# LoRA kernel: splitting the A weights before their transposes, sharing the A drains between two engines, interleaving the set-up with the first duo, and reading ids per duo

A Trainium2 kernel in raw Bass, reviewed for correctness before it was run.

## The reference

~~~python
import numpy as np
import jax
import jax.numpy as jnp
def _softmax(x, axis=-1):
    return jax.nn.softmax(x, axis=axis)
def _gelu(x):
    return jax.nn.gelu(x, approximate=True)
def _silu(x):
    return jax.nn.silu(x)
def _sigmoid(x):
    return jax.nn.sigmoid(x)
def _layernorm(x, axis=-1, eps=1e-05):
    m = jnp.mean(x, axis=axis, keepdims=True)
    v = jnp.var(x, axis=axis, keepdims=True)
    return (x - m) / jnp.sqrt(v + eps)
def _scatter_add(tgt, idx, src, axis=0):
    return tgt.at[idx].add(src)
def _segment_sum(src, seg, n):
    return jax.ops.segment_sum(src, seg, n)
kernel_name = 'mk_cond_resid_d1_seqx_r4_3d6235'
def setup_inputs(seed: int=0):
    np.random.seed(seed)
    _w = jnp.asarray
    def _rec_inputs():
        import jax
        import jax.numpy as jnp
        _rk = jax.random.key(seed)
        x = -0.000125 + 0.9999 * jax.random.normal(jax.random.fold_in(_rk, 1), (64, 64, 1024), jnp.float32)
        _lenS = 64 - jax.random.randint(jax.random.fold_in(_rk, 7), (64,), 0, max(1, 64 // 4) + 1, jnp.int32)
        _lenS2 = 64 - jax.random.randint(jax.random.fold_in(_rk, 8), (64,), 0, max(1, 64 // 4) + 1, jnp.int32)
        itok_B_3_7 = jax.random.randint(jax.random.fold_in(_rk, 11), (64,), 3, 8, jnp.int32)
        return (x, itok_B_3_7)
    x, itok_B_3_7 = _rec_inputs()
    def _L0_cond_setup():
        import jax, jax.numpy as jnp
        import numpy as np
        RANK = 16
        ALPHA = 16.0
        SCALING = ALPHA / RANK
        N_ADAPTERS = 8
        IN_F = 1024
        OUT_F = 1024
        BATCH = 4
        SEQ = 512
        key = jax.random.key(seed)
        kx, ka, kb, ki = jax.random.split(key, 4)
        x = jax.random.normal(kx, (BATCH, SEQ, IN_F), dtype=jnp.float32)
        A = jax.random.normal(ka, (N_ADAPTERS, OUT_F, RANK), dtype=jnp.float32) * 0.02
        B = jax.random.normal(kb, (N_ADAPTERS, RANK, IN_F), dtype=jnp.float32) * 0.02
        adapter_ids = jax.random.randint(ki, (BATCH,), 0, N_ADAPTERS, dtype=jnp.int32)
        return {'x': x, 'A': A, 'B': B, 'adapter_ids': adapter_ids}
    _L0_cond_all = _L0_cond_setup()
    _L0_cond_in = {k: v for k, v in _L0_cond_all.items() if k in ('A', 'B')}
    del _L0_cond_all
    return {'x': x, 'itok_B_3_7': itok_B_3_7, 'L0_cond_A': _L0_cond_in['A'], 'L0_cond_B': _L0_cond_in['B']}
def reference(x, itok_B_3_7, L0_cond_A, L0_cond_B):
    import jax
    import jax.numpy as jnp
    def _L0_cond_ref(x, A, B, adapter_ids):
        import jax, jax.numpy as jnp
        import numpy as np
        RANK = 16
        ALPHA = 16.0
        SCALING = ALPHA / RANK
        N_ADAPTERS = 8
        IN_F = 1024
        OUT_F = 1024
        BATCH = 4
        SEQ = 512
        B_sel = B[adapter_ids]
        A_sel = A[adapter_ids]
        Bx = jnp.einsum('bni,bri->bnr', x, B_sel)
        out = jnp.einsum('bnr,bor->bno', Bx, A_sel)
        return out * SCALING
    x = x + _L0_cond_ref(x, L0_cond_A, L0_cond_B, itok_B_3_7)
    return x
_drawn_inputs = setup_inputs
def setup_inputs(seed=0):
    import zlib
    import numpy as np
    out = dict(_drawn_inputs(seed))
    spreads = {}
    factors = {}
    for name, (base, spread) in spreads.items():
        noise = np.random.default_rng([zlib.crc32(name.encode()), seed]).standard_normal(out[name].shape)
        drawn = base * np.exp(spread * noise) if base else spread * noise
        out[name] = jnp.asarray(drawn.astype(out[name].dtype))
    for name, factor in factors.items():
        out[name] = (out[name] * factor).astype(out[name].dtype)
    return out
~~~

## The kernel before

This version passed the check below.

~~~python
from contextlib import ExitStack
import numpy as np
import concourse.bass as bass
from concourse import mybir
def lora_kernel(nc: bass.Bass, x: bass.AP, ids: bass.AP, a_in: bass.AP, b_in: bass.AP, out: bass.AP):
    F32, F32R, I32 = mybir.dt.float32, mybir.dt.float32r, mybir.dt.int32
    ALU = mybir.AluOpType
    SEQS, SEQ, D = x.shape
    ADAPTERS, RANK, _ = b_in.shape
    P = 128
    CHUNKS = D // P
    PER_TILE = P // SEQ
    DUOS = SEQS // (2 * PER_TILE)
    DUO_SEQS = 2 * PER_TILE
    GROUP = 8
    GROUPS = DUOS // GROUP
    BANK = 512
    HALF = CHUNKS // 2
    Q = D // P
    QUAD = 2 * RANK
    K_UP = 4 * RANK
    A_PIECE = 2
    B_UNITS = 2
    A_UNITS = ADAPTERS
    UP_SHARE = (0, 2, 3, 3)
    rows = x.rearrange("s t d -> (s t) d")
    out_rows = out.rearrange("s t d -> (s t) d")
    ctx = ExitStack()
    with ctx:
        def sb(name, shape, dt=F32):
            return ctx.enter_context(nc.sbuf_tensor(name, shape, dt))
        def pb(name, shape):
            return ctx.enter_context(nc.psum_tensor(name, shape, F32))
        def sem(name):
            return ctx.enter_context(nc.semaphore(name))
        x_ring = sb("x_ring", [P, GROUP * 2 * D])
        a_nat = sb("a_nat", [P, ADAPTERS, Q, RANK])
        a_rep = sb("a_rep", [P, ADAPTERS, Q, K_UP])
        b_nat = sb("b_nat", [ADAPTERS * RANK, D])
        id_row = sb("id_row", [1, SEQS + 2 * DUO_SEQS], I32)
        b_table = sb("b_table", [P, ADAPTERS * CHUNKS * RANK])
        a_high = [sb(f"a_high{i}", [K_UP, D], F32R) for i in range(2)]
        a_table = sb("a_table", [K_UP, ADAPTERS * D], F32R)
        rest_rows = sb("rest_rows", [K_UP, 1])
        ident = sb("ident", [P, P])
        x_t = [sb(f"x_t{i}", [P, CHUNKS, 2, P]) for i in range(2)]
        b_duo = [sb(f"b_duo{i}", [P, CHUNKS, 2, PER_TILE * QUAD]) for i in range(2)]
        bx_parts = [sb(f"bx_parts{i}", [K_UP, 2, PER_TILE, P], F32R) for i in range(2)]
        t_bank = [pb(f"t_bank{i}", [P, BANK]) for i in range(2)]
        bx_bank = [pb(f"bx_bank{i}", [P, BANK]) for i in range(2)]
        y_banks = [pb(f"y_banks{i}", [P, D]) for i in range(2)]
        ids_loaded = sem("ids_loaded")
        ids_padded = sem("ids_padded")
        a_loaded = sem("a_loaded")
        b_loaded = sem("b_loaded")
        a_repeated = sem("a_repeated")
        x_loaded = [sem(f"x_loaded{i}") for i in range(GROUP)]
        stored = [sem(f"stored{i}") for i in range(GROUP)]
        ident_steps = sem("ident_steps")
        rest_steps = sem("rest_steps")
        parts_zeroed = sem("parts_zeroed")
        t_filled = sem("t_filled")
        t_copied = sem("t_copied")
        b_gathered = sem("b_gathered")
        bx_done = sem("bx_done")
        high_done = sem("high_done")
        parts_done = sem("parts_done")
        a_high_done = sem("a_high_done")
        y_filled = sem("y_filled")
        y_drained = sem("y_drained")
        block = ctx.enter_context(nc.Block())
        def x_slot(slot):
            return x_ring[:, slot * 2 * D:(slot + 1) * 2 * D].rearrange("p (t d) -> p t d", t=2)
        def duo_rows(dram, duo):
            return dram[duo * 2 * P:(duo + 1) * 2 * P, :].rearrange("(t p) d -> p t d", p=P)
        def read_ids(engine, duo, duos):
            return nc.values_load_multi_w_load_instructions(
                id_row[0:1, bass.ds((duo + 1) * DUO_SEQS, duos * DUO_SEQS)], engines=[engine.engine],
                min_val=0, max_val=ADAPTERS - 1)[1]
        @block.sync
        def _(sp):
            sp.dma_start(id_row[:, DUO_SEQS:DUO_SEQS + SEQS], ids.rearrange("(o s) -> o s", o=1)).then_inc(ids_loaded, 16)
            sp.dma_start(b_nat[:, :], b_in.rearrange("a r i -> (a r) i")).then_inc(b_loaded, 16)
            sp.dma_start(x_slot(0), duo_rows(rows, 0)).then_inc(x_loaded[0], 16)
            sp.dma_start(a_nat[:, :, :, :].rearrange("p a q r -> p a (q r)"),
                         a_in.rearrange("a (p q) r -> p a (q r)", q=Q)).then_inc(a_loaded, 16)
            for duo in range(1, GROUP):
                sp.dma_start(x_slot(duo), duo_rows(rows, duo)).then_inc(x_loaded[duo], 16)
            for duo in range(DUOS):
                slot = duo % GROUP
                sp.wait_ge(y_drained, A_UNITS + 2 * (duo + 1))
                sp.dma_start(duo_rows(out_rows, duo), x_slot(slot)).then_inc(stored[slot], 16)
                nxt = duo - 1 + GROUP
                if duo >= 1 and nxt < DUOS:
                    sp.wait_ge(stored[nxt % GROUP], 16 * (nxt // GROUP))
                    sp.dma_start(x_slot(nxt % GROUP), duo_rows(rows, nxt)).then_inc(x_loaded[nxt % GROUP], 16)
            for slot in range(GROUP):
                sp.wait_ge(stored[slot], 16 * GROUPS)
        @block.gpsimd
        def _(pool):
            nc.gpsimd.memset(id_row[:, 0:DUO_SEQS], 0).then_inc(ids_padded, 1)
            nc.gpsimd.memset(id_row[:, DUO_SEQS + SEQS:], 0).then_inc(ids_padded, 1)
            nc.gpsimd.memset(ident[:, :], 0.0).then_inc(ident_steps, 1)
            nc.gpsimd.memset(rest_rows[:, :], -1.0).then_inc(rest_steps, 1)
            pool.wait_ge(ident_steps, 1)
            nc.gpsimd.affine_select(out=ident[:, :], in_=ident[:, :], compare_op=ALU.not_equal, fill=1.0,
                                    base=0, pattern=[[-1, P]], channel_multiplier=1).then_inc(ident_steps, 1)
            for step, (first, fill) in enumerate([(3 * RANK, 0.0), (2 * RANK, -1.0), (RANK, 0.0)]):
                pool.wait_ge(rest_steps, step + 1)
                nc.gpsimd.affine_select(out=rest_rows[:, :], in_=rest_rows[:, :], compare_op=ALU.is_ge, fill=fill,
                                        base=-first, pattern=[[0, 1]], channel_multiplier=1).then_inc(rest_steps, 1)
            for i in range(2):
                nc.gpsimd.memset(bx_parts[i][:, :, :, :].bitcast(F32), 0.0).then_inc(parts_zeroed, 1)
        @block.tensor
        def _(pe):
            pe.wait_ge(ident_steps, 2)
            pe.wait_ge(b_loaded, 16)
            for unit in range(B_UNITS):
                for c in range(HALF):
                    last = nc.tensor.transpose(t_bank[unit][:, c * P:(c + 1) * P],
                                               b_nat[:, (unit * HALF + c) * P:(unit * HALF + c + 1) * P], ident[:, :])
                last.then_inc(t_filled, 1)
            for a in range(A_UNITS):
                pe.wait_ge(a_repeated, a // A_PIECE + 1)
                if a >= 2:
                    pe.wait_ge(y_drained, a - 1)
                for q in range(Q):
                    last = nc.tensor.transpose(y_banks[a % 2][0:K_UP, q * P:(q + 1) * P], a_rep[:, a, q, :], ident[:, :])
                last.then_inc(y_filled, 1)
            def transpose_unit(g, u, v):
                half, tile = v // 2, v % 2
                n = B_UNITS + 4 * (GROUP * g + u) + v
                if v == 0:
                    pe.wait_ge(x_loaded[u], 16 * (g + 1))
                pe.wait_ge(t_copied, n - 1)
                for c in range(HALF):
                    at = (u * 2 + tile) * D + (half * HALF + c) * P
                    last = nc.tensor.transpose(t_bank[v % 2][:, c * P:(c + 1) * P], x_ring[:, at:at + P], ident[:, :])
                last.then_inc(t_filled, 1)
            def down(g, u, chunks):
                duo = GROUP * g + u
                for c in chunks:
                    if c == 0:
                        pe.wait_ge(b_gathered, duo + 1)
                    if c % HALF == 0:
                        pe.wait_ge(t_copied, B_UNITS + 4 * duo + 2 * (c // HALF + 1))
                    for tile in range(2):
                        last = nc.tensor.matmul(bx_bank[u % 2][64 * tile:64 * tile + PER_TILE * QUAD, 0:P],
                                                b_duo[u % 2][:, c, tile, :], x_t[u % 2][:, c, tile, :],
                                                start=(c == 0), stop=(c == CHUNKS - 1))
                if chunks[-1] == CHUNKS - 1:
                    last.then_inc(bx_done, 1)
            def up_steps(duo, parity, adapters):
                pe.wait_ge(parts_done, duo + 1)
                for tile in range(2):
                    pe.wait_ge(y_drained, A_UNITS + 2 * duo + tile - 1)
                    for s in range(PER_TILE):
                        for h in range(D // BANK):
                            last = nc.tensor.matmul(
                                y_banks[tile][:, h * BANK:(h + 1) * BANK], bx_parts[parity][:, tile, s, :],
                                a_table[:, bass.ds(adapters[tile * PER_TILE + s] * D + h * BANK, BANK)],
                                start=(s == 0), stop=(s == PER_TILE - 1))
                            if s == PER_TILE - 1 and h == D // BANK - 1:
                                last.then_inc(y_filled, 1)
                            yield
            def step(g, u, adapters, ahead=True, behind=True):
                up = up_steps(GROUP * g + u - 1, (u - 1) % 2, adapters) if behind else iter(())
                for v in range(4):
                    if ahead:
                        transpose_unit(g + (u + 1) // GROUP, (u + 1) % GROUP, v)
                    for _ in range(UP_SHARE[v]):
                        next(up, None)
                    down(g, u, [2 * v, 2 * v + 1])
                for _ in up:
                    pass
            for v in range(4):
                transpose_unit(0, 0, v)
            pe.wait_ge(ids_loaded, 16)
            pe.wait_ge(ids_padded, 2)
            with pe.Fori(0, GROUPS) as g:
                adapters = read_ids(pe, GROUP * g - 1, GROUP)
                for u in range(GROUP):
                    own = adapters[u * DUO_SEQS:(u + 1) * DUO_SEQS]
                    if u == 0:
                        with pe.If(g):
                            step(g, u, own)
                        with pe.Else():
                            step(g, u, own, behind=False)
                    elif u == GROUP - 1:
                        with pe.If(GROUPS - 1 - g):
                            step(g, u, own)
                        with pe.Else():
                            step(g, u, own, ahead=False)
                    else:
                        step(g, u, own)
            for _ in up_steps(DUOS - 1, (DUOS - 1) % 2, read_ids(pe, DUOS - 1, 1)):
                pass
        @block.scalar
        def _(act):
            for unit in range(B_UNITS):
                act.wait_ge(t_filled, unit + 1)
                nc.scalar.copy(
                    b_table[:, :].rearrange("p (a c r) -> p c a r", a=ADAPTERS, c=CHUNKS)
                    [:, unit * HALF:(unit + 1) * HALF],
                    t_bank[unit][:, :].rearrange("p (c a r) -> p c a r", c=HALF, a=ADAPTERS)).then_inc(t_copied, 1)
            for a in range(A_UNITS):
                act.wait_ge(y_filled, a + 1)
                if a >= 2:
                    act.wait_ge(y_drained, a - 1)
                nc.scalar.copy(a_high[a % 2][:, :], y_banks[a % 2][0:K_UP, :]).then_inc(a_high_done, 1)
            act.wait_ge(ids_loaded, 16)
            act.wait_ge(ids_padded, 2)
            act.wait_ge(t_copied, B_UNITS)
            act.wait_ge(parts_zeroed, 2)
            def prepare(g, u, adapters):
                for k in range(DUO_SEQS):
                    tile, s = k // PER_TILE, k % PER_TILE
                    source = b_table[:, bass.ds(adapters[k] * (CHUNKS * RANK), CHUNKS * RANK)]
                    last = nc.scalar.copy(
                        b_duo[u % 2][:, :, tile, s * QUAD:(s + 1) * QUAD].rearrange("p c (e r) -> p c e r", e=2),
                        source.rearrange("p (c r) -> p c r", c=CHUNKS).unsqueeze(2)
                        .to_broadcast([P, CHUNKS, 2, RANK]))
                    if k == DUO_SEQS - 1:
                        last.then_inc(b_gathered, 1)
                    half, tile = k // 2, k % 2
                    act.wait_ge(t_filled, B_UNITS + 4 * (GROUP * g + u) + k + 1)
                    nc.scalar.copy(x_t[u % 2][:, half * HALF:(half + 1) * HALF, tile, :],
                                   t_bank[k % 2][:, :].rearrange("p (c n) -> p c n", c=HALF)).then_inc(t_copied, 1)
            def split_high(g, u):
                duo = GROUP * g + u
                act.wait_ge(bx_done, duo + 1)
                act.wait_ge(y_filled, A_UNITS + 2 * duo - 2)
                for k in range(DUO_SEQS):
                    tile, s = k // PER_TILE, k % PER_TILE
                    last = nc.scalar.copy(bx_parts[u % 2][0:QUAD, tile, s, s * SEQ:(s + 1) * SEQ],
                                          bx_bank[u % 2][64 * tile + QUAD * s:64 * tile + QUAD * (s + 1),
                                                         s * SEQ:(s + 1) * SEQ])
                last.then_inc(high_done, 1)
            prepare(0, 0, read_ids(act, 0, 1))
            with act.Fori(0, GROUPS) as g:
                adapters = read_ids(act, GROUP * g + 1, GROUP)
                for u in range(GROUP):
                    own = adapters[u * DUO_SEQS:(u + 1) * DUO_SEQS]
                    if u < GROUP - 1:
                        prepare(g, u + 1, own)
                    else:
                        with act.If(GROUPS - 1 - g):
                            prepare(g + 1, 0, own)
                    split_high(g, u)
        @block.vector
        def _(dve):
            dve.wait_ge(a_loaded, 16)
            for a in range(0, ADAPTERS, A_PIECE):
                nc.vector.tensor_copy(
                    a_rep[:, a:a + A_PIECE, :, :].rearrange("p a q (e r) -> p (a q) e r", r=RANK),
                    a_nat[:, a:a + A_PIECE, :, :].rearrange("p a q r -> p (a q) r").unsqueeze(2)
                    .to_broadcast([P, A_PIECE * Q, K_UP // RANK, RANK])).then_inc(a_repeated, 1)
            dve.wait_ge(rest_steps, 4)
            for a in range(A_UNITS):
                dve.wait_ge(a_high_done, a + 1)
                nc.vector.scalar_tensor_tensor(
                    a_table[:, a * D:(a + 1) * D].rearrange("k (p q) -> k q p", q=Q),
                    a_high[a % 2][:, :].rearrange("k (q p) -> k q p", q=Q), rest_rows[:, 0:1],
                    y_banks[a % 2][0:K_UP, :].rearrange("k (q p) -> k q p", q=Q),
                    op0=ALU.mult, op1=ALU.add).then_inc(y_drained, 1)
            def split_rest(duo, parity):
                dve.wait_ge(high_done, duo + 1)
                for k in range(DUO_SEQS):
                    tile, s = k // PER_TILE, k % PER_TILE
                    cols = slice(s * SEQ, (s + 1) * SEQ)
                    last = nc.vector.tensor_tensor(
                        bx_parts[parity][QUAD:2 * QUAD, tile, s, cols],
                        bx_bank[parity][64 * tile + QUAD * s:64 * tile + QUAD * (s + 1), cols],
                        bx_parts[parity][0:QUAD, tile, s, cols], ALU.subtract)
                last.then_inc(parts_done, 1)
            def add_x(duo, slot):
                for tile in range(2):
                    dve.wait_ge(y_filled, A_UNITS + 2 * duo + tile + 1)
                    here = x_ring[:, bass.ds(slot * (2 * D) + tile * D, D)]
                    nc.vector.tensor_tensor(here, y_banks[tile][:, :], here, ALU.add).then_inc(y_drained, 1)
            with dve.Fori(0, GROUPS) as g:
                with dve.Fori(0, GROUP // 2) as two:
                    for parity in range(2):
                        slot = two * 2 + parity
                        split_rest(g * GROUP + slot, parity)
                        add_x(g * GROUP + slot, slot)
def kernel(x, itok_B_3_7, L0_cond_A, L0_cond_B):
    import concourse.bacc as bacc
    from concourse.bass_utils import run_bass_kernel_spmd
    nc = bacc.Bacc("TRN2", target_bir_lowering=False, num_devices=1)
    arrays, args = {}, []
    for name, a in (("x", x), ("ids", itok_B_3_7), ("A", L0_cond_A), ("B", L0_cond_B)):
        a = np.ascontiguousarray(a)
        arrays[f"in_{name}"] = a
        args.append(nc.dram_tensor(f"in_{name}", a.shape, mybir.dt.from_np(a.dtype), kind="ExternalInput").ap())
    out = nc.dram_tensor("out_y", x.shape, mybir.dt.float32, kind="ExternalOutput").ap()
    lora_kernel(nc, *args, out)
    return run_bass_kernel_spmd(nc, [arrays], core_ids=[0]).results[0]["out_y"]
~~~

## The change

The change shortens the kernel's start and tail. A is split into float32r high and rest parts once, in natural layout, so each transposed A unit needs only one plain copy into `a_table`; the vector engine drains even units from `y_banks[0]` and the scalar engine drains odd units from `y_banks[1]`. The A transposes are interleaved with the first duo's x transposes on the tensor engine, and the odd A copies with the first `prepare` on the scalar engine. Adapter ids are read per duo instead of per group, and the last duo is stored tile by tile so its first half leaves earlier.

~~~diff
--- before.py
+++ after.py
@@ -18,12 +18,12 @@
     HALF = CHUNKS // 2
     Q = D // P
     QUAD = 2 * RANK
     K_UP = 4 * RANK
-    A_PIECE = 2
     B_UNITS = 2
     A_UNITS = ADAPTERS
-    UP_SHARE = (0, 2, 3, 3)
+    A_EVEN = A_UNITS // 2
+    UP_SHARE = (0, 0, 4, 4)
     rows = x.rearrange("s t d -> (s t) d")
     out_rows = out.rearrange("s t d -> (s t) d")
     ctx = ExitStack()
     with ctx:
@@ -34,15 +34,13 @@
         def sem(name):
             return ctx.enter_context(nc.semaphore(name))
         x_ring = sb("x_ring", [P, GROUP * 2 * D])
         a_nat = sb("a_nat", [P, ADAPTERS, Q, RANK])
-        a_rep = sb("a_rep", [P, ADAPTERS, Q, K_UP])
+        a_parts = sb("a_parts", [P, ADAPTERS * Q, 4, RANK], F32R)
         b_nat = sb("b_nat", [ADAPTERS * RANK, D])
         id_row = sb("id_row", [1, SEQS + 2 * DUO_SEQS], I32)
         b_table = sb("b_table", [P, ADAPTERS * CHUNKS * RANK])
-        a_high = [sb(f"a_high{i}", [K_UP, D], F32R) for i in range(2)]
         a_table = sb("a_table", [K_UP, ADAPTERS * D], F32R)
-        rest_rows = sb("rest_rows", [K_UP, 1])
         ident = sb("ident", [P, P])
         x_t = [sb(f"x_t{i}", [P, CHUNKS, 2, P]) for i in range(2)]
         b_duo = [sb(f"b_duo{i}", [P, CHUNKS, 2, PER_TILE * QUAD]) for i in range(2)]
         bx_parts = [sb(f"bx_parts{i}", [K_UP, 2, PER_TILE, P], F32R) for i in range(2)]
@@ -52,64 +50,63 @@
         ids_loaded = sem("ids_loaded")
         ids_padded = sem("ids_padded")
         a_loaded = sem("a_loaded")
         b_loaded = sem("b_loaded")
-        a_repeated = sem("a_repeated")
+        a_split = sem("a_split")
         x_loaded = [sem(f"x_loaded{i}") for i in range(GROUP)]
         stored = [sem(f"stored{i}") for i in range(GROUP)]
+        last_stored = [sem(f"last_stored{i}") for i in range(2)]
         ident_steps = sem("ident_steps")
-        rest_steps = sem("rest_steps")
         parts_zeroed = sem("parts_zeroed")
         t_filled = sem("t_filled")
         t_copied = sem("t_copied")
         b_gathered = sem("b_gathered")
         bx_done = sem("bx_done")
         high_done = sem("high_done")
         parts_done = sem("parts_done")
-        a_high_done = sem("a_high_done")
+        a_odd_copied = sem("a_odd_copied")
         y_filled = sem("y_filled")
         y_drained = sem("y_drained")
         block = ctx.enter_context(nc.Block())
         def x_slot(slot):
             return x_ring[:, slot * 2 * D:(slot + 1) * 2 * D].rearrange("p (t d) -> p t d", t=2)
         def duo_rows(dram, duo):
             return dram[duo * 2 * P:(duo + 1) * 2 * P, :].rearrange("(t p) d -> p t d", p=P)
-        def read_ids(engine, duo, duos):
+        def read_ids(engine, duo):
             return nc.values_load_multi_w_load_instructions(
-                id_row[0:1, bass.ds((duo + 1) * DUO_SEQS, duos * DUO_SEQS)], engines=[engine.engine],
+                id_row[0:1, bass.ds((duo + 1) * DUO_SEQS, DUO_SEQS)], engines=[engine.engine],
                 min_val=0, max_val=ADAPTERS - 1)[1]
         @block.sync
         def _(sp):
             sp.dma_start(id_row[:, DUO_SEQS:DUO_SEQS + SEQS], ids.rearrange("(o s) -> o s", o=1)).then_inc(ids_loaded, 16)
-            sp.dma_start(b_nat[:, :], b_in.rearrange("a r i -> (a r) i")).then_inc(b_loaded, 16)
-            sp.dma_start(x_slot(0), duo_rows(rows, 0)).then_inc(x_loaded[0], 16)
             sp.dma_start(a_nat[:, :, :, :].rearrange("p a q r -> p a (q r)"),
                          a_in.rearrange("a (p q) r -> p a (q r)", q=Q)).then_inc(a_loaded, 16)
-            for duo in range(1, GROUP):
+            sp.dma_start(b_nat[:, :], b_in.rearrange("a r i -> (a r) i")).then_inc(b_loaded, 16)
+            for duo in range(GROUP):
                 sp.dma_start(x_slot(duo), duo_rows(rows, duo)).then_inc(x_loaded[duo], 16)
-            for duo in range(DUOS):
+            for duo in range(DUOS - 1):
                 slot = duo % GROUP
-                sp.wait_ge(y_drained, A_UNITS + 2 * (duo + 1))
+                sp.wait_ge(y_drained, A_EVEN + 2 * (duo + 1))
                 sp.dma_start(duo_rows(out_rows, duo), x_slot(slot)).then_inc(stored[slot], 16)
                 nxt = duo - 1 + GROUP
                 if duo >= 1 and nxt < DUOS:
                     sp.wait_ge(stored[nxt % GROUP], 16 * (nxt // GROUP))
                     sp.dma_start(x_slot(nxt % GROUP), duo_rows(rows, nxt)).then_inc(x_loaded[nxt % GROUP], 16)
-            for slot in range(GROUP):
+            for tile in range(2):
+                sp.wait_ge(y_drained, A_EVEN + 2 * (DUOS - 1) + tile + 1)
+                sp.dma_start(duo_rows(out_rows, DUOS - 1)[:, tile, :],
+                             x_slot(GROUP - 1)[:, tile, :]).then_inc(last_stored[tile], 16)
+            for slot in range(GROUP - 1):
                 sp.wait_ge(stored[slot], 16 * GROUPS)
+            for tile in range(2):
+                sp.wait_ge(last_stored[tile], 16)
         @block.gpsimd
         def _(pool):
             nc.gpsimd.memset(id_row[:, 0:DUO_SEQS], 0).then_inc(ids_padded, 1)
-            nc.gpsimd.memset(id_row[:, DUO_SEQS + SEQS:], 0).then_inc(ids_padded, 1)
             nc.gpsimd.memset(ident[:, :], 0.0).then_inc(ident_steps, 1)
-            nc.gpsimd.memset(rest_rows[:, :], -1.0).then_inc(rest_steps, 1)
             pool.wait_ge(ident_steps, 1)
             nc.gpsimd.affine_select(out=ident[:, :], in_=ident[:, :], compare_op=ALU.not_equal, fill=1.0,
                                     base=0, pattern=[[-1, P]], channel_multiplier=1).then_inc(ident_steps, 1)
-            for step, (first, fill) in enumerate([(3 * RANK, 0.0), (2 * RANK, -1.0), (RANK, 0.0)]):
-                pool.wait_ge(rest_steps, step + 1)
-                nc.gpsimd.affine_select(out=rest_rows[:, :], in_=rest_rows[:, :], compare_op=ALU.is_ge, fill=fill,
-                                        base=-first, pattern=[[0, 1]], channel_multiplier=1).then_inc(rest_steps, 1)
             for i in range(2):
                 nc.gpsimd.memset(bx_parts[i][:, :, :, :].bitcast(F32), 0.0).then_inc(parts_zeroed, 1)
         @block.tensor
         def _(pe):
@@ -119,14 +116,17 @@
                 for c in range(HALF):
                     last = nc.tensor.transpose(t_bank[unit][:, c * P:(c + 1) * P],
                                                b_nat[:, (unit * HALF + c) * P:(unit * HALF + c + 1) * P], ident[:, :])
                 last.then_inc(t_filled, 1)
-            for a in range(A_UNITS):
-                pe.wait_ge(a_repeated, a // A_PIECE + 1)
+            def a_unit(a):
+                if a == 0:
+                    pe.wait_ge(a_split, 3)
                 if a >= 2:
-                    pe.wait_ge(y_drained, a - 1)
+                    pe.wait_ge(a_odd_copied if a % 2 else y_drained, a // 2)
                 for q in range(Q):
-                    last = nc.tensor.transpose(y_banks[a % 2][0:K_UP, q * P:(q + 1) * P], a_rep[:, a, q, :], ident[:, :])
+                    last = nc.tensor.transpose(
+                        y_banks[a % 2][0:K_UP, q * P:(q + 1) * P],
+                        a_parts[:, a * Q + q, :, :].rearrange("p e r -> p (e r)").bitcast(F32), ident[:, :])
                 last.then_inc(y_filled, 1)
             def transpose_unit(g, u, v):
                 half, tile = v // 2, v % 2
                 n = B_UNITS + 4 * (GROUP * g + u) + v
@@ -152,9 +152,9 @@
                     last.then_inc(bx_done, 1)
             def up_steps(duo, parity, adapters):
                 pe.wait_ge(parts_done, duo + 1)
                 for tile in range(2):
-                    pe.wait_ge(y_drained, A_UNITS + 2 * duo + tile - 1)
+                    pe.wait_ge(y_drained, A_EVEN + 2 * duo + tile - 1)
                     for s in range(PER_TILE):
                         for h in range(D // BANK):
                             last = nc.tensor.matmul(
                                 y_banks[tile][:, h * BANK:(h + 1) * BANK], bx_parts[parity][:, tile, s, :],
@@ -172,49 +172,58 @@
                         next(up, None)
                     down(g, u, [2 * v, 2 * v + 1])
                 for _ in up:
                     pass
+            a_unit(0)
+            a_unit(1)
             for v in range(4):
                 transpose_unit(0, 0, v)
+                a_unit(2 + v)
+            for a in range(6, A_UNITS):
+                a_unit(a)
             pe.wait_ge(ids_loaded, 16)
-            pe.wait_ge(ids_padded, 2)
+            pe.wait_ge(ids_padded, 1)
             with pe.Fori(0, GROUPS) as g:
-                adapters = read_ids(pe, GROUP * g - 1, GROUP)
                 for u in range(GROUP):
-                    own = adapters[u * DUO_SEQS:(u + 1) * DUO_SEQS]
                     if u == 0:
+                        own = read_ids(pe, GROUP * g - 1)
                         with pe.If(g):
                             step(g, u, own)
                         with pe.Else():
-                            step(g, u, own, behind=False)
+                            step(g, u, None, behind=False)
+                            pe.wait_ge(a_odd_copied, A_UNITS - A_EVEN)
                     elif u == GROUP - 1:
                         with pe.If(GROUPS - 1 - g):
                             step(g, u, own)
                         with pe.Else():
                             step(g, u, own, ahead=False)
                     else:
                         step(g, u, own)
-            for _ in up_steps(DUOS - 1, (DUOS - 1) % 2, read_ids(pe, DUOS - 1, 1)):
+                    if u < GROUP - 1:
+                        own = read_ids(pe, GROUP * g + u)
+            for _ in up_steps(DUOS - 1, (DUOS - 1) % 2, read_ids(pe, DUOS - 1)):
                 pass
         @block.scalar
         def _(act):
+            act.wait_ge(a_loaded, 16)
+            nc.scalar.copy(a_parts[:, :, 0, :], a_nat[:, :, :, :].rearrange("p a q r -> p (a q) r")).then_inc(a_split, 1)
             for unit in range(B_UNITS):
                 act.wait_ge(t_filled, unit + 1)
                 nc.scalar.copy(
                     b_table[:, :].rearrange("p (a c r) -> p c a r", a=ADAPTERS, c=CHUNKS)
                     [:, unit * HALF:(unit + 1) * HALF],
                     t_bank[unit][:, :].rearrange("p (c a r) -> p c a r", c=HALF, a=ADAPTERS)).then_inc(t_copied, 1)
-            for a in range(A_UNITS):
+            def copy_a(a):
                 act.wait_ge(y_filled, a + 1)
-                if a >= 2:
-                    act.wait_ge(y_drained, a - 1)
-                nc.scalar.copy(a_high[a % 2][:, :], y_banks[a % 2][0:K_UP, :]).then_inc(a_high_done, 1)
+                nc.scalar.copy(a_table[:, a * D:(a + 1) * D].rearrange("k (p q) -> k q p", q=Q),
+                               y_banks[a % 2][0:K_UP, :].rearrange("k (q p) -> k q p", q=Q)).then_inc(a_odd_copied, 1)
             act.wait_ge(ids_loaded, 16)
-            act.wait_ge(ids_padded, 2)
             act.wait_ge(t_copied, B_UNITS)
             act.wait_ge(parts_zeroed, 2)
-            def prepare(g, u, adapters):
+            def prepare(g, u, adapters, adapters_beside=()):
                 for k in range(DUO_SEQS):
+                    if k < len(adapters_beside):
+                        copy_a(adapters_beside[k])
                     tile, s = k // PER_TILE, k % PER_TILE
                     source = b_table[:, bass.ds(adapters[k] * (CHUNKS * RANK), CHUNKS * RANK)]
                     last = nc.scalar.copy(
                         b_duo[u % 2][:, :, tile, s * QUAD:(s + 1) * QUAD].rearrange("p c (e r) -> p c e r", e=2),
@@ -235,35 +244,30 @@
                     last = nc.scalar.copy(bx_parts[u % 2][0:QUAD, tile, s, s * SEQ:(s + 1) * SEQ],
                                           bx_bank[u % 2][64 * tile + QUAD * s:64 * tile + QUAD * (s + 1),
                                                          s * SEQ:(s + 1) * SEQ])
                 last.then_inc(high_done, 1)
-            prepare(0, 0, read_ids(act, 0, 1))
+            own = read_ids(act, 0)
+            copy_a(1)
+            prepare(0, 0, own, range(3, A_UNITS, 2))
             with act.Fori(0, GROUPS) as g:
-                adapters = read_ids(act, GROUP * g + 1, GROUP)
                 for u in range(GROUP):
-                    own = adapters[u * DUO_SEQS:(u + 1) * DUO_SEQS]
                     if u < GROUP - 1:
-                        prepare(g, u + 1, own)
+                        prepare(g, u + 1, read_ids(act, GROUP * g + u + 1))
                     else:
                         with act.If(GROUPS - 1 - g):
-                            prepare(g + 1, 0, own)
+                            prepare(g + 1, 0, read_ids(act, GROUP * g + u + 1))
                     split_high(g, u)
         @block.vector
         def _(dve):
-            dve.wait_ge(a_loaded, 16)
-            for a in range(0, ADAPTERS, A_PIECE):
-                nc.vector.tensor_copy(
-                    a_rep[:, a:a + A_PIECE, :, :].rearrange("p a q (e r) -> p (a q) e r", r=RANK),
-                    a_nat[:, a:a + A_PIECE, :, :].rearrange("p a q r -> p (a q) r").unsqueeze(2)
-                    .to_broadcast([P, A_PIECE * Q, K_UP // RANK, RANK])).then_inc(a_repeated, 1)
-            dve.wait_ge(rest_steps, 4)
-            for a in range(A_UNITS):
-                dve.wait_ge(a_high_done, a + 1)
-                nc.vector.scalar_tensor_tensor(
-                    a_table[:, a * D:(a + 1) * D].rearrange("k (p q) -> k q p", q=Q),
-                    a_high[a % 2][:, :].rearrange("k (q p) -> k q p", q=Q), rest_rows[:, 0:1],
-                    y_banks[a % 2][0:K_UP, :].rearrange("k (q p) -> k q p", q=Q),
-                    op0=ALU.mult, op1=ALU.add).then_inc(y_drained, 1)
+            dve.wait_ge(a_split, 1)
+            nc.vector.tensor_tensor(a_parts[:, :, 1, :], a_nat[:, :, :, :].rearrange("p a q r -> p (a q) r"),
+                                    a_parts[:, :, 0, :], ALU.subtract).then_inc(a_split, 1)
+            dve.wait_ge(a_split, 2)
+            nc.vector.tensor_copy(a_parts[:, :, 2:4, :], a_parts[:, :, 0:2, :]).then_inc(a_split, 1)
+            for a in range(0, A_UNITS, 2):
+                dve.wait_ge(y_filled, a + 1)
+                nc.vector.tensor_copy(a_table[:, a * D:(a + 1) * D].rearrange("k (p q) -> k q p", q=Q),
+                                      y_banks[a % 2][0:K_UP, :].rearrange("k (q p) -> k q p", q=Q)).then_inc(y_drained, 1)
             def split_rest(duo, parity):
                 dve.wait_ge(high_done, duo + 1)
                 for k in range(DUO_SEQS):
                     tile, s = k // PER_TILE, k % PER_TILE
~~~

## The check

The check is the build for the chip, then a run in the instruction-level simulator with its race detector on. The run must end, and the outputs must be finite and agree with the reference within bounds. The ways it can end:

A. it passes
B. a data race: two accesses to the same memory (SBUF, PSUM or DRAM) that nothing orders, a PSUM bank conflict among them
C. a semaphore race: a wait that different increments can meet, or an increment or clear that is not ordered with a wait and can change what the wait sees
D. deadlock or hang: instructions wait on each other for ever, whether the build finds the cycle, the simulator stops, or the run times out
E. NaN or inf turns up in an output or on the way
F. wrong values: finite, but they differ from the reference by more than the check allows
G. a read of memory that was never written or still holds another tile's data, or an access out of bounds
H. the build refuses the kernel: no space, an operand or instruction that the hardware rules do not allow, or a check of the builder such as low-precision accumulation
I. the chip stops the program with an error

## The review, before the run

**Set-up interleaving (least trusted).** Two in-order queues now mix the A units with the first duo's x units, so their orders must be compatible.

The tensor engine runs `a_unit(0)`, `a_unit(1)`, then T0, A2, T1, A3, T2, A4, T3, A5, and finally A6, A7. Tv is `transpose_unit(0, 0, v)` and Aa is `a_unit(a)`. With n = 2 + v, Tv waits `pe.wait_ge(t_copied, n - 1)`, which is t_copied ≥ v + 1.

The scalar engine copies the two B units (t_copied = 2), does `copy_a(1)`, then calls `prepare(0, 0, own, range(3, A_UNITS, 2))`. Each k from 0 to 2 runs `copy_a(adapters_beside[k])` first. It then does the `b_duo` copy, waits for `t_filled`, and only then does the `x_t` copy that increments `t_copied`.

- T0 needs t_copied ≥ 1 and T1 needs ≥ 2. The B copies satisfy both.
- A2 needs y_drained ≥ 1, from the vector copy of unit 0. A3 needs a_odd_copied ≥ 1, from `copy_a(1)`. Both arrive, and y_filled reaches 4.
- k = 0: `copy_a(3)` needs y_filled ≥ 4, which holds. The `x_t` copy needs t_filled ≥ 3, which T0 supplied. t_copied becomes 3.
- T2 needs t_copied ≥ 3 and passes. A4 needs y_drained ≥ 2 and passes. y_filled becomes 5.
- T3 has n = 5 and needs t_copied ≥ 4. Only the `x_t` copy at k = 1 can supply that.
- k = 1: `copy_a(5)` comes first and waits `act.wait_ge(y_filled, a + 1)`, which is y_filled ≥ 6. Only A5 can supply that, and A5 stands behind T3 in the tensor queue.

The tensor engine therefore holds at t_copied = 3 wanting 4, and the scalar engine holds at y_filled = 5 wanting 6. No other instruction increments either semaphore. The vector engine then waits for unit 6 (y_filled ≥ 7), and sync waits on `y_drained`. The cycle does not depend on timing or data. The earlier version finished every A unit before the first x transpose, so it had no such cycle.

**Other areas checked.**

- `a_split`: the scalar copy makes it 1, the vector subtract waits for 1 and makes it 2, and the vector copy waits for 2 and makes it 3. `a_unit(0)` waits for 3. The two incrementing engines are ordered. The vector read of `a_nat` is ordered through the scalar engine's `a_loaded` wait.
- A layout: `(e r)` gives rows high, rest, high, rest. That is what the removed `rest_rows` pattern (0, -1, 0, -1) produced. Writing already rounded float32r values again loses nothing more.
- `y_banks` reuse by A: even units wait on `y_drained`, odd ones on `a_odd_copied`, each for a // 2. The two draining engines use different banks.
- First up-projection: tile 0 waits only for y_drained ≥ 3, but `parts_done` ≥ 1 follows all four even copies in vector order. The Else branch waits for all four odd copies.
- `y_drained` in the store loop: the total is 4 + 32 = 36. The last tiles wait for 35 and 36.
- Stores: slots 0–6 reach 32, slot 7 has one full store plus two `last_stored` halves. Reloads wait for 16.
- Ids: the tensor engine reads the front padding once, after `ids_padded` ≥ 1. The unwritten tail columns 68–71 could be read only by the scalar engine at g = 1, u = 7, which the If skips. Each `own` matches the duo whose up-projection uses it.
- `UP_SHARE` sums to 8, the number of up steps. The steady loop's waits stay satisfiable.
- Space: SBUF is about 153 KiB per partition, less than before. PSUM uses exactly eight banks.
- Builder rules: the float32r to float32 bitcast keeps the element size, and the matmul operands are still written as float32r.

Chances: A 2%, B 1%, C 1%, D 93%, E 0%, F 1%, G 0%, H 2%, I 0%.

Forecast: D

## The result

The version deadlocked.

~~~text
DeadlockException: Deadlock detected!
simulate(): machine quiescent with 42 timeline(s) still parked — deadlock:
  core 0 I-1872: parked on SemWait { wait: SyncWait { sync_type: semaphore, id: 132, ant_name: Some("y_filled"), wait_mode: sem_ge_imm, wait_value: Some(6), wait_reg: None }, receive_overhead_ns: 8 }
  core 0 I-205: parked on DeviceAcquire { device: Engine { engine: PE, component: WAIT_STAGE }, role: OTHER, parts: DeviceParts { mask: 65535, mode: 0 } }
  core 0 I-205: parked on SemWait { wait: SyncWait { sync_type: semaphore, id: 126, ant_name: Some("t_copied"), wait_mode: sem_ge_imm, wait_value: Some(4), wait_reg: None }, receive_overhead_ns: 29 }
  core 0 I-206: parked on DeviceAcquire { device: Engine { engine: PE, component: WAIT_STAGE }, role: OTHER, parts: DeviceParts { mask: 65535, mode: 0 } }
  core 0 I-207: parked on DeviceAcquire { device: Engine { engine: PE, component: WAIT_STAGE }, role: OTHER, parts: DeviceParts { mask: 65535, mode: 0 } }
  core 0 I-208: parked on DeviceAcquire { device: Engine { engine: PE, component: WAIT_STAGE }, role: OTHER, parts: DeviceParts { mask: 65535, mode: 0 } }
  core 0 I-210: parked on DeviceAcquire { device: Engine { engine: PE, component: WAIT_STAGE }, role: OTHER, parts: DeviceParts { mask: 65535, mode: 0 } }
  core 0 I-211: parked on DeviceAcquire { device: Engine { engine: PE, component: WAIT_STAGE }, role: OTHER, parts: DeviceParts { mask: 65535, mode: 0 } }
  core 0 I-212: parked on DeviceAcquire { device: Engine { engine: PE, component: WAIT_STAGE }, role: OTHER, parts: DeviceParts { mask: 65535, mode: 0 } }
  core 0 I-213: parked on DeviceAcquire { device: Engine { engine: PE, component: WAIT_STAGE }, role: OTHER, parts: DeviceParts { mask: 65535, mode: 0 } }
  core 
~~~

## The repair

A later version passed the same check. Against the failing version:

~~~diff
--- before.py
+++ after.py
@@ -219,10 +219,8 @@
             act.wait_ge(ids_loaded, 16)
             act.wait_ge(t_copied, B_UNITS)
             act.wait_ge(parts_zeroed, 2)
-            def prepare(g, u, adapters, adapters_beside=()):
+            def prepare(g, u, adapters, a_after={}):
                 for k in range(DUO_SEQS):
-                    if k < len(adapters_beside):
-                        copy_a(adapters_beside[k])
                     tile, s = k // PER_TILE, k % PER_TILE
                     source = b_table[:, bass.ds(adapters[k] * (CHUNKS * RANK), CHUNKS * RANK)]
                     last = nc.scalar.copy(
@@ -235,6 +233,8 @@
                     act.wait_ge(t_filled, B_UNITS + 4 * (GROUP * g + u) + k + 1)
                     nc.scalar.copy(x_t[u % 2][:, half * HALF:(half + 1) * HALF, tile, :],
                                    t_bank[k % 2][:, :].rearrange("p (c n) -> p c n", c=HALF)).then_inc(t_copied, 1)
+                    if k in a_after:
+                        copy_a(a_after[k])
             def split_high(g, u):
                 duo = GROUP * g + u
                 act.wait_ge(bx_done, duo + 1)
@@ -247,7 +247,8 @@
                 last.then_inc(high_done, 1)
             own = read_ids(act, 0)
             copy_a(1)
-            prepare(0, 0, own, range(3, A_UNITS, 2))
+            prepare(0, 0, own, {1: 3, 3: 5})
+            copy_a(7)
             with act.Fori(0, GROUPS) as g:
                 for u in range(GROUP):
                     if u < GROUP - 1:
~~~

## Which parts matter

Each of these was run through the same check:

- only the part of the repair at lines 222 to 225 (from `def prepare(g, u, adapters, adapters_beside=()):`) of the failing version: deadlocked, as before
- the repair without its part at lines 238 to 238 (from `def split_high(g, u):`) of the failing version: deadlocked, as before
- the repair without its part at lines 250 to 250 (from `prepare(0, 0, own, range(3, A_UNITS, 2))`) of the failing version: was refused by the build ("IndexError: range object index out of range /   line 301, in kernel: lora_kernel(nc, *args, out) /   line 205, in lora_kernel: @block.scalar")

## Why

The fault is the order of the scalar engine's work in the first `prepare`, set against the order of the tensor engine's new interleaving.

**Tensor engine, in code order.** It runs `a_unit(0)` and `a_unit(1)`, then `transpose_unit(0, 0, v)` followed by `a_unit(2 + v)` for v = 0 to 3, then units 6 and 7. At v = 3, `n = B_UNITS + 4 * (GROUP * g + u) + v` is 5, so `pe.wait_ge(t_copied, n - 1)` asks for 4. That wait stands before `a_unit(5)`, whose increment is the sixth of `y_filled`.

**Scalar engine, in code order.** The two B copies bring `t_copied` to 2, and `copy_a(1)` follows. The call `prepare(0, 0, own, range(3, A_UNITS, 2))` then begins each of its first three trips with `copy_a(adapters_beside[k])`, ahead of that trip's `x_t` copy.

- At k = 0, `copy_a(3)` needs `y_filled` ≥ 4, which units 0 to 3 supply. The `x_t` copy then brings `t_copied` to 3.
- At k = 1, `copy_a(5)` stands first and needs `y_filled` ≥ 6. The `x_t` copy that would make `t_copied` 4 stands behind it.

After unit 4, `y_filled` is 5. The tensor engine waits for the fourth `t_copied`, which is behind `copy_a(5)` on the scalar engine. The scalar engine waits for the sixth `y_filled`, which is behind the v = 3 transposes on the tensor engine. The printed part of the tool's list shows both of these waits: I-1872 on `y_filled` with value 6, and I-205 on `t_copied` with value 4. I-206 and the later entries printed queue for the tensor engine's wait stage. The rest of the list is cut off.

**The repair.** The two lines `if k in a_after:` / `copy_a(a_after[k])` now come after the trip's `x_t` copy. At k = 1, the `x_t` copy that brings `t_copied` to 4 stands ahead of `copy_a(3)`. `copy_a(3)` needs only `y_filled` ≥ 4, and with `copy_a(1)` it gives the `a_odd_copied` ≥ 2 that unit 5 asks for. After k = 3, `copy_a(5)` finds the v = 3 transposes no longer blocked, so unit 5 can arrive. `copy_a(7)` follows the whole call. The cycle is gone, so this is a cure and not a silencing.

**The partial runs.** They show that the parts depend on one another, not that each one separately breaks the cycle.

- Lines 222 to 225 alone remove the early copies and issue none in their place. By counting, `a_odd_copied` stays at 1 and unit 5 wants 2. This deadlock differs from the first, although the run is reported only as "deadlocked, as before".
- Without the part at line 238, copies 3 and 5 are missing again. Unit 5 stops in the same place, and `copy_a(7)` waits for a `y_filled` of 8 that cannot come.
- Without the part at line 250, `a_after` is the range 3, 5, 7. Then `k in a_after` is true at k = 3, and `a_after[3]` lies past its three entries, which is the `IndexError`.

**A smaller repair, not run.** Keep `adapters_beside` and the call, and move only its `if` and `copy_a` to the end of the loop body. By counting, copies 3, 5 and 7 then follow the `x_t` copies of k = 0, 1 and 2, and every wait is met. If so, the schedule `{1: 3, 3: 5}` and the separate `copy_a(7)` are a choice of spacing. The evidence does not settle this.

## On a chip

The same program would hang on a chip, because neither wait can be met at any timing. By the code the two waits hold each other's increments, and the Trainium skill's page "Debugging Trainium Hangs" lists unsatisfiable semaphore waits as a cause of hangs at kernel level; no chip run is shown.

## The review in hindsight

The forecast was right, and the review gave the two blocked waits with the same wanted values, 4 and 6, that the tool later printed: "The tensor engine therefore holds at t_copied = 3 wanting 4, and the scalar engine holds at y_filled = 5 wanting 6."

The deciding step was writing the tensor order out as "T0, A2, T1, A3, T2, A4, T3, A5" and carrying both counters through the scalar engine's trips. At k = 1 it noted that `copy_a(5)` comes before the `x_t` copy, and that A5 "stands behind T3 in the tensor queue". Checking k = 0 alone would have looked safe, since `copy_a(3)` needs only 4.

Its sentence "No other instruction increments either semaphore." is too broad: later `x_t` copies and `up_steps` increment them too, but all of those stand behind the two blocked waits. The repair edits only `prepare` and its first call and adds `copy_a(7)` after that call, and the repaired version passed, so nothing shown contradicts the review's other checks. It named the cycle but gave no order that would avoid it.

## What to carry to other kernels

When a change interleaves two chains of work on two in-order engines, write both instruction orders side by side and carry every semaphore through them with real numbers, for each trip and not only the first. A wait placed ahead of an increment is safe only if whatever meets that wait does not itself stand behind the increment. Here one extra copy at the head of a loop body closed the cycle in the second trip, and the repair that placed the copies after the increment passed. When only part of a repair is kept, count again, because dropping a producer can give another deadlock.
